# A change to a kernel

A Trainium2 kernel in raw Bass. Each change is traced through the code before it is run; then its result is given, and at the end why.

## The inputs

The reference program's inputs, by name, type and shape:

~~~text
x: float32 [8, 512, 256]
cond_1024: float32 [8, 256]
mask_BxS_bk1: bool [8, 512]
L0_cond_Wq: float32 [256, 256]
L0_cond_bq: float32 [256]
L0_cond_Wk: float32 [256, 256]
L0_cond_bk: float32 [256]
L0_cond_Wv: float32 [256, 256]
L0_cond_bv: float32 [256]
L0_cond_Wo: float32 [256, 256]
L0_cond_bo: float32 [256]
L0_cond_Wln1: float32 [256, 512]
L0_cond_bln1: float32 [512]
L0_cond_Wln2: float32 [256, 512]
L0_cond_bln2: float32 [512]
L0_cond_W1: float32 [256, 1024]
L0_cond_b1: float32 [1024]
L0_cond_W2: float32 [1024, 256]
L0_cond_b2: float32 [256]
L1_cond_W_mod: float32 [256, 1536]
L1_cond_b_mod: float32 [1536]
L1_cond_W_qkv: float32 [256, 3072]
L1_cond_W_out: float32 [1024, 256]
L1_cond_b_out: float32 [256]
L1_cond_W1: float32 [256, 1024]
L1_cond_b1: float32 [1024]
L1_cond_W2: float32 [1024, 256]
L1_cond_b2: float32 [256]
L2_cond_qkv_w: float32 [768, 256]
L2_cond_qkv_b: float32 [768]
L2_cond_proj_w: float32 [256, 256]
L2_cond_proj_b: float32 [256]
L2_cond_fc1_w: float32 [1024, 256]
L2_cond_fc1_b: float32 [1024]
L2_cond_fc2_w: float32 [256, 1024]
L2_cond_fc2_b: float32 [256]
L2_cond_ada_w: float32 [1536, 256]
L2_cond_ada_b: float32 [1536]
L3_cond_norm1_w: float32 [256]
L3_cond_norm1_b: float32 [256]
L3_cond_norm2_w: float32 [256]
L3_cond_norm2_b: float32 [256]
L3_cond_adaln1_W: float32 [256, 768]
L3_cond_adaln1_b: float32 [768]
L3_cond_adaln2_W: float32 [256, 768]
L3_cond_adaln2_b: float32 [768]
L3_cond_in_proj_W: float32 [256, 1024]
L3_cond_conv_w: float32 [512, 1, 4]
L3_cond_conv_b: float32 [512]
L3_cond_x_proj_W: float32 [512, 80]
L3_cond_dt_proj_W: float32 [16, 512]
L3_cond_dt_proj_b: float32 [512]
L3_cond_A_log: float32 [512, 32]
L3_cond_Dp: float32 [512]
L3_cond_out_proj_W: float32 [512, 256]
L3_cond_w1: float32 [256, 384]
L3_cond_w2: float32 [256, 384]
L3_cond_w3: float32 [384, 256]
~~~

## The kernel

This version passes the check below. Parts that the changes do not touch are left out, as marked.

~~~python
import concourse.bass as bass
from concourse import mybir
import math
from contextlib import ExitStack
from dataclasses import dataclass
FP32 = mybir.dt.float32
FP32R = mybir.dt.float32r
BF16 = mybir.dt.bfloat16
U8 = mybir.dt.uint8
ALU = mybir.AluOpType
ACT = mybir.ActivationFunctionType
AX = mybir.AxisListType
P = 128
B, T, D = 8, 512, 256
# ... lines 15 to 45 left out
        self.of = dict(zip(names, pool))
# ... lines 47 to 49 left out
    def at(self, name, n):
        return self.of[name], self.batch * self.each.get(name, 0) + n
# ... lines 52 to 122 left out
        self.S, self.ident, self.half, self.eps = S, ident, half, eps
# ... lines 124 to 132 left out
        S = self.S
# ... lines 134 to 139 left out
        S = self.S
# ... lines 141 to 147 left out
        S = self.S
# ... lines 149 to 154 left out
        S = self.S
# ... lines 156 to 162 left out
        S = self.S
# ... lines 164 to 204 left out
    def __init__(self, sb, S, cur, ident, ones, bank, columns, rows=None, diag=None):
        self.S, self.cur, self.ident, self.ones, self.bank, self.columns = S, cur, ident, ones, bank, columns
# ... lines 207 to 240 left out
def mlp_tensor(nc, pe, S, banks, hT, w1, w2, g, norm, ahead=None):
# ... lines 242 to 268 left out
class Modulation:
# ... lines 270 to 303 left out
    def load_rest(self, sp):
        self.load_x(sp, 1)
        self.load_w(sp, 1)
        self.load_x(sp, 2)
    def masks_out(self, sp):
        sp.wait_ge(self.s_mask, 4)
        for name, row in (("valid", self.v32), ("valid16", self.v16), ("bar16", self.bar), ("ones16", self.ones16)):
            sp.dma_start(self.io[name], row[:, :]).then_inc(self.s_mask_out, 16)
        sp.wait_ge(self.s_mask_out, 64)
    def constants(self, pool):
        nc, s_c = self.nc, self.s_consts
        nc.gpsimd.memset(self.ident[:, :], 0.0).then_inc(s_c, 1)
        pool.wait_ge(s_c, 1)
        nc.gpsimd.affine_select(out=self.ident[:, :], in_=self.ident[:, :], compare_op=ALU.not_equal, fill=1.0,
                                base=0, pattern=[[-1, P]], channel_multiplier=1).then_inc(s_c, 1)
        nc.gpsimd.memset(self.ones[:, :], 1.0).then_inc(s_c, 1)
        nc.gpsimd.memset(self.c["half"][:, :], -0.5).then_inc(s_c, 1)
        pool.wait_ge(s_c, 4)
    def silu(self, act):
        act.wait_ge(self.s_in, 64)
        self.nc.scalar.activation(self.scT[:, :, :], self.cT[:, :, :], ACT.Silu).then_inc(self.s_silu, 1)
    def fill(self, pe, m):
        n = m >= MOD1
        part = (self.FIRST, self.REST)[n]
        if m == part.start:
            pe.wait_ge(self.s_in, 64)
            pe.wait_ge(self.s_w[n], 16)
            if n:
                pe.wait_ge(self.s_silu, 1)
        for c in range(DC):
            last = self.nc.tensor.matmul(self.acc[n][:, m, :], self.w[:, c, m * P:(m + 1) * P],
                                         (self.scT if n else self.cT)[:, c, :], start=(c == 0), stop=(c == DC - 1))
        if m == part.stop - 1:
            last.then_inc(self.s_filled[n], 1)
    def step(self, instruction):
        instruction.then_inc(self.s_steps, 1)
        self.done += 1
    def columns(self, dve, n, scales):
        nc, mod = self.nc, self.mod
        part = slice((self.FIRST, self.REST)[n].start, (self.FIRST, self.REST)[n].stop)
        dve.wait_ge(self.s_filled[n], 1)
        self.step(nc.vector.tensor_tensor(mod[:, :, part].rearrange("p b m -> p m b"), self.acc[n][:, part, :],
                                          self.bias[:, part].unsqueeze(2).broadcast_to([P, part.stop - part.start, B]),
                                          ALU.add))
        dve.wait_ge(self.s_steps, self.done)
        for col in scales:
            self.step(nc.vector.tensor_scalar(mod[:, :, col:col + DC], mod[:, :, col:col + DC], 1.0, None, ALU.add))
        dve.wait_ge(self.s_steps, self.done)
    def first_columns(self, dve):
        self.columns(dve, 0, [MOD0, MOD0 + 2 * DC])
    def rest_columns(self, dve):
        nc, mod = self.nc, self.mod
        self.columns(dve, 1, [m + k * DC for m in (MOD1, MOD2, MOD3) for k in (1, 4)])
        for k in range(2):
            for c in range(DC):
                sh, sc = MOD3 + 3 * k * DC + c, MOD3 + (3 * k + 1) * DC + c
                n = k * DC + c
                self.step(nc.vector.scalar_tensor_tensor(mod[:, :, sh], mod[:, :, sc], self.nb[:, n:n + 1],
                                                         mod[:, :, sh], ALU.mult, ALU.add))
        dve.wait_ge(self.s_steps, self.done)
        for n in range(2 * DC):
            sc = MOD3 + (3 * (n // DC) + 1) * DC + n % DC
            self.step(nc.vector.tensor_scalar(mod[:, :, sc], mod[:, :, sc], self.nw[:, n:n + 1], None, ALU.mult))
    def mask_rows(self, dve):
        self.nc.vector.memset(self.ones16[:, :], 1.0).then_inc(self.s_mask, 1)
        dve.wait_ge(self.s_mask_in, 16)
        self.nc.vector.tensor_copy(self.v32[:, :], self.m8[:, :]).then_inc(self.s_mask, 1)
        self.nc.vector.tensor_copy(self.v16[:, :], self.m8[:, :]).then_inc(self.s_mask, 1)
        self.nc.vector.tensor_scalar(self.bar[:, :], self.m8[:, :], 1.0, 1e9, ALU.subtract,
                                     ALU.mult).then_inc(self.s_mask, 1)
def narrow_attention_layer(nc, consts, io, tag, mod0, eps, masked, pool_of, regions):
    ident, ones, mod = consts["ident"], consts["ones"], consts["mod"]
    x = consts["x"]
    gated = masked
    k_max = STACK + (1 if masked else 0)
    k_all = k_max + 2
    if masked:
        scale1, shift1, gate1, scale2, shift2, gate2 = DC, 0, 2 * DC, 4 * DC, 3 * DC, 5 * DC
    else:
        scale1, shift1, gate1, scale2, shift2, gate2 = 0, DC, None, 2 * DC, 3 * DC, None
# ... lines 384 to 390 stand in the diff
    GATES_AT = TILES + 6
    SUMS_AT = LEAD + (NG - 1) * GT + 8
    SPREADS_AT = (SUMS_AT + 4, SUMS_AT + 6, SUMS_AT + 8)
    AHEAD_AT_UP = 7
    QK_BANKS, V_BANKS, UP_BANKS, EARLY_MAX_BANK = (7, 6, 0, 1), (2, 3), (4, 5, 2, 3), 4
    RES_STEPS = 3 if gated else 2
    STATS_AT, SCALED_AT, FILLED_AT = LEAD + 10, LEAD + 14, TILES + 2
    SECOND_AT = 13
    JOINED = B - 1
    CUR_AT = LEAD + 6
    FIRST_ROWS_AT = GT + 4
    FIRST_QK_BANKS, FIRST_V_BANKS = (7, 6, 0, 1), (7, 6)
    if True:
        sb = Arena(nc, tag, regions)
        wq, wk, wv = (sb(f"w{n}", [P, DC, D], FP32) for n in "qkv")
        wo = sb("wo", [P, NG, D], FP32)
        w1 = sb("w1", [P, DC, MLP], FP32)
        w2 = sb("w2", [P, MC, D], FP32)
        bqk = sb("bqk", [P, 2 * DC], FP32)
        bv, bo, b2 = (sb(n, [P, D], FP32) for n in ("bv", "bo", "b2"))
        b1 = sb("b1", [P, MC], FP32)
        cur = sb("cur", [P, n_mod], FP32)
        qk = sb("qk", [P, 2 * DC, T], FP32)
        parts = sb("parts", [P, 2 * DC, SPLIT, T], BF16)
        qs = sb("q_stack", [k_all, H, T], BF16)
        ks = sb("k_stack", [k_all, H, T], BF16)
        va = sb("v_and_ones", [P, TT, H, 2 * HD], FP32)
        mx = sb("row_max", [P, NG, TT, GH], FP32)
        mrow = sb("max_rows", [GH, 2, T], BF16)
        probs = sb("probs", [P, SLOTS, T], FP32)
        oT = sb("oT", [P, NG, T], FP32)
        rec = sb("rec", [P, NG, TT, GH], FP32)
        rec_rep = sb("rec_rep", [P, NG, TT, GH, 2 * HD], FP32)
        sel_sum = sb("sel_sum", [P, GH], FP32)
        g = sb("g", [P, MC, T], FP32)
        tmp = sb("res_tmp", [P, 2, 2, D], FP32)
        pm = sb("q_valid", [P, T], FP32) if masked else None
        scratch = nc.dram_tensor(f"{tag}_parts_dram", (DC, 2, P, SPLIT, T), BF16, kind="Internal").ap()
# ... lines 429 to 435 stand in the diff
        max_bank = lambda n: bank[n % RING0] if n < LEAD else slot_bank(late_slot(n))
        pair = lambda n: psum[:, 4 - 2 * (n // 2 % 2):6 - 2 * (n // 2 % 2), :]
        sum_cols = lambda gg: bank[6][:, gg * TT * GH:(gg + 1) * TT * GH]
        S = Semaphores(pool_of, LN_SEMS + [
            "load", "ones", "ones_in", "zeroed", "sel", "late", "cur", "gate_diag", "gate_filled", "gate_rows", "qk_filled", "v_filled", "qk", "part1", "rest", "part2",
            "part3", "v", "parts_out0", "parts_out1", "parts_out2", "parts_out3", "stacks0", "stacks1", "valid_in",
            "mask_in", "max_filled", "max_taken", "maxT_filled", "max_part1", "max_part2", "max_rows", "st_filled",
            "exp", "av", "oT", "sum_filled", "rec", "rec_rep", "head_filled", "oT_norm", "y_filled", "res", "up_filled", "gelu",
            "down_filled", "mlp_out", "mlp_res"], {
            "cur_ahead": 1, "stats": 2 * TT, "aggr": 2 * TT, "var_eps": 2, "rstd": 2, "xn": 2 * TT, "hT_filled": 2 * DC,
            "hT": 2 * DC, "cur": 1, "gate_diag": 2 * DC, "gate_filled": 1, "gate_rows": 1, "qk_filled": 2 * DC,
            "v_filled": 2, "qk": 2 * DC, "part1": 2 * DC, "rest": 2 * DC, "part2": 2 * DC, "part3": 2 * DC, "v": 2,
            "parts_out0": 16, "parts_out1": 16, "parts_out2": 16, "parts_out3": 16, "stacks0": 16 * 2 * len(Q_PART),
            "stacks1": 16 * 2 * len(Q_PART), "valid_in": 16, "mask_in": 32, "max_filled": TILES, "max_taken": TILES,
            "maxT_filled": NG, "max_part1": NG, "max_part2": NG, "max_rows": 32 * NG, "st_filled": TILES // 2,
            "exp": TILES // 2, "av": TT * NG, "oT": NG, "sum_filled": 2, "rec": 2, "rec_rep": 2, "head_filled": NG,
            "oT_norm": NG, "y_filled": 2, "res": 2 * RES_STEPS, "up_filled": MC, "gelu": MC, "down_filled": 2,
            "mlp_out": 2, "mlp_res": 2 * RES_STEPS})
        norm = Norm(sb, S, ident, consts["half"], eps)
        hT, hT_mlp = sb("hT", [P, DC, T], FP32), sb("hT_mlp", [P, DC, T], FP32)
        ahead = NormAhead(norm, consts, sb, hT, mod0, n_mod, scale1, shift1)
        gates = Gates(sb, S, cur, ident, ones, bank[0], [gate1, gate2]) if gated else None
        LOADS, LATE = 6, 5 + GH
        def load(sp):
            for to, of in ((wq, "wq"), (wk, "wk"), (wv, "wv")):
                sp.dma_start(to[:, :, :], io[tag + of].rearrange("(c p) n -> p c n", p=P)).then_inc(S["load"], 16)
            sp.dma_start(bqk[:, 0:DC], io[tag + "bq"]).then_inc(S["load"], 16)
            sp.dma_start(bqk[:, DC:2 * DC], io[tag + "bk"]).then_inc(S["load"], 16)
            sp.dma_start(bv[:, :], io[tag + "bv"].unsqueeze(0).broadcast_to([P, D])).then_inc(S["load"], 16)
        def late_sync(sp):
            for to, of in ((w1, "w1"), (w2, "w2")):
                sp.dma_start(to[:, :, :], io[tag + of].rearrange("(c p) n -> p c n", p=P)).then_inc(S["late"], 16)
            for to, of in ((bo, "bo"), (b2, "b2")):
                sp.dma_start(to[:, :], io[tag + of].unsqueeze(0).broadcast_to([P, D])).then_inc(S["late"], 16)
            sp.dma_start(b1[:, :], io[tag + "b1"]).then_inc(S["late"], 16)
            sp.wait_ge(*S.at("zeroed", 1))
            wo_v = io[tag + "wo"].rearrange("(g j d) n -> j d g n", j=GH, d=HD)
            for j in range(GH):
                sp.dma_start(wo[j * 2 * HD:j * 2 * HD + HD, :, :], wo_v[j]).then_inc(S["late"], 16)
        def late_gpsimd(pool):
            nc.gpsimd.memset(wo[:, :, :], 0.0).then_inc(S["zeroed"], 1)
            nc.gpsimd.memset(sel_sum[:, :], 0.0).then_inc(S["sel"], 1)
            pool.wait_ge(*S.at("sel", 1))
            nc.gpsimd.affine_select(out=sel_sum[:, :], in_=sel_sum[:, :], compare_op=ALU.not_equal, fill=1.0,
                                    base=-HD, pattern=[[-2 * HD, GH]], channel_multiplier=1).then_inc(S["sel"], 1)
        def valid_sync(sp, b):
            if masked:
                sp.dma_start(pm[:, :], io["valid"][bass.ds(b, 1), :].broadcast_to([P, T])).then_inc(S["valid_in"], 16)
        def parts_out(sp, m):
            sp.wait_ge(*S.at("part3", m + 1))
            sp.dma_start(scratch[m // 2, m % 2, :, :, :], parts[:, m, :, :]).then_inc(S[f"parts_out{m}"], 16)
        def stack_in(sp, c, which):
            stack, part = ((qs, Q_PART), (ks, K_PART))[which]
            sp.wait_ge(*S.at(f"parts_out{2 * c + which}", 16))
            for s, p_ in enumerate(part):
                of = scratch[c, which, :, p_, :].rearrange("(h d) t -> d h t", d=HD)
                sp.dma_start(stack[s * HD:(s + 1) * HD, c * CH:(c + 1) * CH, :], of).then_inc(S[f"stacks{c}"], 16)
        def max_rows_in(sp, gg, done):
            sp.wait_ge(*S.at("max_part2", done))
            for k in range(2):
                sp.dma_start(qs[k_max + k:k_max + k + 1, gg * GH:(gg + 1) * GH, :],
                             mrow[:, k, :]).then_inc(S["max_rows"], 16)
            sp.wait_ge(*S.at("max_rows", 32 * done))
        def qkv_sync(sp, b):
            parts_out(sp, 0)
            if masked:
                row = lambda a: a[bass.ds(b, 1), :].unsqueeze(1).broadcast_to([1, H, T])
                sp.dma_start(qs[STACK:STACK + 1, :, :], row(io["valid16"])).then_inc(S["mask_in"], 16)
                sp.dma_start(ks[STACK:STACK + 1, :, :], row(io["bar16"])).then_inc(S["mask_in"], 16)
            parts_out(sp, 1)
            stack_in(sp, 0, 0)
            parts_out(sp, 2)
            parts_out(sp, 3)
            stack_in(sp, 0, 1)
            stack_in(sp, 1, 0)
            stack_in(sp, 1, 1)
            if masked:
                sp.wait_ge(*S.at("mask_in", 32))
            for c in range(DC):
                sp.wait_ge(*S.at(f"stacks{c}", 16 * 2 * len(Q_PART)))
# ... lines 516 to 743 left out
        def sync_batch(sp, b, F):
            more, more2, x_b = about(b)
# ... lines 746 to 749 left out
            if more:
# ... lines 751 to 753 left out
            if more:
# ... lines 755 to 759 left out
        def gpsimd_batch(pool, b, F):
            more, more2, x_b = about(b)
# ... lines 762 to 776 left out
        def vector_batch(dve, b, F):
            more, more2, x_b = about(b)
# ... lines 779 to 814 left out
            if more:
# ... lines 816 to 823 left out
            if more:
# ... lines 825 to 833 left out
            if more:
# ... lines 835 to 841 left out
                for k in range(2):
                    take_v(dve, k)
                part3(dve, 2)
                part3(dve, 3)
            if more2:
                ahead.vector(nc, dve, b + 2, 1)
            if more:
                for n in range(LEAD):
                    take_max(dve, n, LATER + n + 1)
                    if n == FIRST_ROWS_AT:
                        make_max_rows(dve, bank[EARLY_MAX_BANK], NG)
            if b + 1 >= JOINED:
                residual(nc, dve, S, bank[6:8], b2[:, :], gates.rows[:, 1, :] if gated else None, tmp, x_b, 1,
                         "down_filled")
            if F:
                F.vector_end(dve)
        def scalar_batch(act, b, F):
            more, more2, x_b = about(b)
            def head_out(gg):
                act.wait_ge(*S.at("av", TT * (gg + 1)))
                nc.scalar.activation(oT[:, gg, :], bank[7], ACT.Copy).then_inc(S["oT"], 1)
            for n in range(0, TILES, 2):
                act.wait_ge(*S.at("st_filled", n // 2 + 1))
                if n >= SLOTS:
                    act.wait_ge(*S.at("av", (n - SLOTS) // GH + 1))
                nc.scalar.activation(probs[:, n % SLOTS:n % SLOTS + 2, :], pair(n), ACT.Exp,
                                     scale=float(HD) ** -0.5).then_inc(S["exp"], 1)
                if n >= GT and n % GT == 2:
                    head_out(n // GT - 1)
                if F and n == FILLED_AT - LEAD + 2:
                    F.modulated(nc, act, bank[0:DC])
                if gated and n == GATES_AT - LEAD + 2:
                    if S.batch:
                        act.wait_ge(*S.at("mlp_res", 0))
                    gates.scalar(nc, act)
            head_out(NG - 1)
            if F:
                F.scalar_heads(act)
            if more:
                part1(act, 0)
                part1(act, 1)
                part2(act, 0)
            act.wait_ge(*S.at("cur", 1))
            norm.scalar(nc, act, 0, bank[4:4 + DC], hT_mlp, cur, scale2, shift2)
            if F:
                F.scalar_norm(act)
            if more:
                part2(act, 1)
                part1(act, 2)
                part1(act, 3)
            for j in range(MC):
                if j == 1 and more:
                    part2(act, 2)
                    part2(act, 3)
                if j == 1 and F:
                    F.scalar_gelu(act)
                act.wait_ge(*S.at("up_filled", j + 1))
                nc.scalar.activation(g[:, j, :], bank[UP_BANKS[j % 4]],
                                     ACT.Gelu_apprx_tanh if masked else ACT.Gelu,
                                     bias=b1[:, j:j + 1]).then_inc(S["gelu"], 1)
                if j + 1 == AHEAD_AT_UP and more2:
                    ahead.scalar(nc, act, 1, bank[0:DC])
                if j + 1 == AHEAD_AT_UP and F:
                    F.scalar_up(act)
            if b + 1 < JOINED:
                for k in range(2):
                    act.wait_ge(*S.at("down_filled", k + 1))
                    nc.scalar.activation(tmp[:, k, :, :].rearrange("p t n -> p (t n)"), bank[6 + k],
                                         ACT.Copy).then_inc(S["mlp_out"], 1)
            if F:
                F.scalar_end(act)
        def tensor_batch(pe, b, F):
            more, more2, x_b = about(b)
            def slot_free(pe, slot):
                of = slot - len(LATE_RING)
                rows = sum(rows_slot(gg) < of for gg in range(1, NG))
                if rows + 1 < NG and rows_slot(rows + 1) == of:
                    pe.wait_ge(*S.at("max_part2", rows + 1))
                elif of >= 0 or S.batch:
                    pe.wait_ge(*S.at("max_taken", of - rows + 1))
# ... lines 922 to 927 stand in the diff
                pe.wait_ge(*S.at("max_taken", GT * (gg + 1) - LEAD))
                slot_free(pe, rows_slot(gg))
                max_transposes(pe, gg, slot_bank(rows_slot(gg)))
            def scores_T(n):
                if n % GT == 0 and (n or S.batch):
                    pe.wait_ge(*S.at("max_rows", 32 * (n // GT)))
                if n >= 4:
                    pe.wait_ge(*S.at("exp", n // 2 - 1))
                for i in range(2):
                    gg, k, j = n // GT, n // GH % TT, n % GH + i
                    last = nc.tensor.matmul(pair(n)[:, i, :], ks[0:k_all, gg * GH + j, k * P:(k + 1) * P],
                                            qs[0:k_all, gg * GH + j, :], start=True, stop=True)
                last.then_inc(S["st_filled"], 1)
            def values(q):
                gg, k = q // TT, q % TT
                if k == 0 and gg:
                    pe.wait_ge(*S.at("oT", gg))
                if q == 0 and S.batch:
                    pe.wait_ge(*S.at("mlp_out", 0))
                pe.wait_ge(*S.at("exp", 2 * (q + 1)))
                for j in range(GH):
                    last = nc.tensor.matmul(bank[7][2 * HD * j:2 * HD * (j + 1), :],
                                            va[:, k, gg * GH + j, :], probs[:, (GH * q + j) % SLOTS, :],
                                            start=(k == 0), stop=(k == TT - 1))
                last.then_inc(S["av"], 1)
            def sums(groups):
                pe.wait_ge(*S.at("oT", groups[-1] + 1))
                for gg in groups:
                    for t in range(TT):
                        last = nc.tensor.matmul(sum_cols(gg)[:, t * GH:(t + 1) * GH],
                                                oT[:, gg, t * P:(t + 1) * P], sel_sum[:, :],
                                                start=True, stop=True)
                last.then_inc(S["sum_filled"], 1)
            def spread(gg):
                pe.wait_ge(*S.at("rec_rep", 1 if gg < NG - 1 else 2))
                if gg >= 2:
                    pe.wait_ge(*S.at("oT_norm", gg - 1))
                else:
                    pe.wait_ge(*S.at("max_taken", LATER))
                for t in range(TT):
                    rows = rec_rep[:, gg, t, :, :].rearrange("p j r -> p (j r)")
                    last = nc.tensor.transpose(bank[gg % 2][:, t * P:(t + 1) * P], rows, ident[:, :])
                last.then_inc(S["head_filled"], 1)
            def project_out(t, groups):
                for gg in groups:
                    last = nc.tensor.matmul(psum[:, 2 + t, 0:D], oT[:, gg, t * P:(t + 1) * P], wo[:, gg, :],
                                            start=(gg == 0), stop=(gg == NG - 1))
                return last
            for n in range(LEAD, TILES + GT + LEAD):
                if n < TILES:
                    late_scores(n)
                if n % GT == 2 and LEAD < n < TILES + GT:
                    max_rows(n // GT - 1)
                m = n - LEAD - 1
                if m >= 0 and m % 2 == 0 and m < TILES:
                    scores_T(m)
                if F and n == FILLED_AT:
                    pe.wait_ge(*S.at("max_taken", LATER))
                    F.transposes(nc, pe, ident, bank[0:DC])
                if gated and n == GATES_AT:
                    pe.wait_ge(*S.at("max_taken", LATER))
                    if F:
                        pe.wait_ge(*F.S.at("hT", DC))
                    gates.tensor(nc, pe)
                if n == SUMS_AT:
                    pe.wait_ge(*S.at("max_part2", NG - 1))
                    if b == 0:
                        pe.wait_ge(*S.at("sel", 2))
                    sums(range(NG - 1))
                if n in SPREADS_AT:
                    if gated and n == SPREADS_AT[0]:
                        pe.wait_ge(*S.at("gate_rows", 1))
                    if F and n == SPREADS_AT[0]:
                        pe.wait_ge(*F.S.at("hT", DC))
                    spread(SPREADS_AT.index(n))
                if m > GH and m % GH == 3 and m < TILES + GH:
                    values(m // GH - 1)
            pe.wait_ge(*S.at("exp", TILES // 2))
            pe.wait_ge(*S.at("oT_norm", NG - 1))
            if b == 0:
                pe.wait_ge(*S.at("late", 16 * LATE))
            project_out(0, range(NG - 1))
            pe.wait_ge(*S.at("rec", 1))
            sums((NG - 1,))
            for t in range(1, TT):
                project_out(t, range(NG - 1))
            spread(NG - 1)
            if more:
                project_qk(pe, 0)
            pe.wait_ge(*S.at("oT_norm", NG))
            for t in range(TT):
                last = project_out(t, (NG - 1,))
                if t % 2:
                    last.then_inc(S["y_filled"], 1)
            if more:
                for m in range(1, 2 * DC):
                    project_qk(pe, m)
                for k in range(2):
                    pe.wait_ge(*S.at("res", 1))
                    project_v(pe, k)
            if F:
                F.tensor_project(pe)
            norm.tensor(nc, pe, 0, bank[4:4 + DC])
            if F:
                F.tensor_norm(pe)
            pe.wait_ge(*S.at("hT", DC))
            for j in range(MC):
                if j in (2, 3):
                    if more:
                        pe.wait_ge(*S.at("v", j - 1))
                elif j >= 4:
                    pe.wait_ge(*S.at("gelu", j - 3))
                for c in range(DC):
                    last = nc.tensor.matmul(bank[UP_BANKS[j % 4]], w1[:, c, j * P:(j + 1) * P],
                                            hT_mlp[:, c, :], start=(c == 0), stop=(c == DC - 1))
                last.then_inc(S["up_filled"], 1)
                if j + 1 == AHEAD_AT_UP and more2:
                    pe.wait_ge(*S.at("qk", 2 * DC))
                    norm.tensor(nc, pe, 1, bank[0:DC])
                if j + 1 == AHEAD_AT_UP and F:
                    F.tensor_up(pe)
            pe.wait_ge(*S.at("gelu", MC))
            if F:
                F.tensor_down(pe)
            if more:
                pe.wait_ge(*S.at("qk", 2 * DC))
            if more2:
                pe.wait_ge(*S.at("hT", 2 * DC))
            early = 0
            for t in range(TT):
                for j in range(MC):
                    last = nc.tensor.matmul(bank[6 + t // 2][:, (t % 2) * D:(t % 2 + 1) * D],
                                            g[:, j, t * P:(t + 1) * P], w2[:, j, :],
# ... lines 1061 to 1067 stand in the diff
                        if early == FIRST_ROWS_AT:
                            pe.wait_ge(*S.at("max_taken", LATER + GT))
                            max_transposes(pe, 0, bank[EARLY_MAX_BANK])
                        early += 1
            if F:
                pe.wait_ge(*S.at("res", 2 * 2 * RES_STEPS))
                F.tensor_end(pe)
        def body(following):
            for part in (range(JOINED), range(JOINED, B)):
                F = following if part.stop == B else None
                with nc.Block() as block:
                    @block.sync
                    def _(sp):
                        for b in part:
                            S.batch = b - part.start
                            sync_batch(sp, b, F)
                    @block.gpsimd
                    def _(pool):
                        for b in part:
                            S.batch = b - part.start
                            gpsimd_batch(pool, b, F)
                    @block.vector
                    def _(dve):
                        for b in part:
                            S.batch = b - part.start
                            vector_batch(dve, b, F)
                    @block.scalar
                    def _(act):
                        for b in part:
                            S.batch = b - part.start
                            scalar_batch(act, b, F)
                    @block.tensor
                    def _(pe):
                        for b in part:
                            S.batch = b - part.start
                            tensor_batch(pe, b, F)
                S.batch = 0
                nc.all_engine_barrier(sems_to_clear=consts["all_sems"] if F else S.range)
        return first, alone, body
def wide_attention_layer(nc, consts, io, tag, mod0, eps, pool_of, regions):
    ident, ones, mod, x = consts["ident"], consts["ones"], consts["mod"], consts["x"]
    shift1, scale1, gate1, shift2, scale2, gate2 = (k * DC for k in range(6))
    n_mod = 6 * DC
    PAIRS = H // 2
    UNITS = PAIRS * TT
    LEAD = 2
    EARLY = UNITS - LEAD
    RING = 4
    SLOTS = 4
    LEAD_PAIRS = 2
    IN_LOOP = 3 * (PAIRS - LEAD_PAIRS)
    PROJ = 3 * PAIRS
    STATS_AT, SCALED_AT, AHEAD_AT_UNIT, GATES_AT = 21, 23, (25, 26), 28
    LEAD_AT_UP, NEXT_AT_UP = 4, 6
    NEXT_STATS_AT, NEXT_SCALED_AT, NEXT_AT_UNIT = 24, 25, (27, 28)
    JOINED = B - 1
    RES_STEPS = 3
    if True:
        sb = Arena(nc, tag, regions)
        wq, wk, wv = (sb(f"w{n}", [P, DC, INNER1], FP32) for n in "qkv")
        wo = sb("wo", [P, PAIRS, D], FP32)
        w1 = sb("w1", [P, DC, MLP], FP32)
        w2 = sb("w2", [P, MC, D], FP32)
        bo, b2 = (sb(n, [P, D], FP32) for n in ("bo", "b2"))
        b1 = sb("b1", [P, MC], FP32)
        cur = sb("cur", [P, n_mod], FP32)
        qT, kT = sb("qT", [P, RING, T], FP32), sb("kT", [P, RING, T], FP32)
        v = sb("v", [P, RING // 2, TT, 2 * P], FP32)
        neg_max, sums, rec = (sb(n, [P, SLOTS, 2], FP32) for n in ("neg_max", "sums", "rec"))
        probs = sb("probs", [P, SLOTS, 2, T], FP32)
        probs_T = sb("probs_T", [P, 2, 2, TT, T], FP32)
        oT = sb("oT", [P, PAIRS, T], FP32)
        g = sb("g", [P, MC, T], FP32)
        tmp = sb("res_tmp", [P, 2, 2, D], FP32)
        psum = consts["psum"]
        bank = [psum[:, n, :] for n in range(8)]
        S = Semaphores(pool_of, LN_SEMS + [
            "load", "late", "cur", "gate_diag", "gate_filled", "gate_rows", "proj_filled", "proj", "st_filled", "neg_max", "exp", "rec",
            "normed", "tr_filled0", "tr_filled1", "probs_T0", "probs_T1", "av", "oT", "y_filled", "res", "up_filled",
            "gelu", "down_filled"], {
# ... lines 1148 to 1252 left out
        def about(b):
            more = b + 1 < B
            return more, 1 if more else 0, x[:, b, :, :]
        def sync_batch(sp, b, F):
            more, n_mlp, x_b = about(b)
# ... lines 1258 to 1264 left out
        def gpsimd_batch(pool, b, F):
            more, n_mlp, x_b = about(b)
            for i in range(EARLY):
                if i == SCALED_AT - 1 and more:
# ... lines 1269 to 1274 left out
            if more:
# ... lines 1276 to 1283 left out
        def vector_batch(dve, b, F):
            more, n_mlp, x_b = about(b)
# ... lines 1286 to 1293 left out
            for u in range(UNITS):
# ... lines 1295 to 1306 left out
                if u == STATS_AT and more:
                    ahead.stats(nc, dve, b + 1, 0)
                if u == SCALED_AT and more:
# ... lines 1310 to 1326 left out
            if more:
# ... lines 1328 to 1332 left out
        def scalar_batch(act, b, F):
            more, n_mlp, x_b = about(b)
# ... lines 1335 to 1343 left out
            for u in range(UNITS):
# ... lines 1345 to 1357 left out
                if u in AHEAD_AT_UNIT and more:
# ... lines 1359 to 1368 left out
            if more:
# ... lines 1370 to 1385 left out
            if more:
# ... lines 1387 to 1390 left out
        def tensor_batch(pe, b, F):
            more, n_mlp, x_b = about(b)
# ... lines 1393 to 1420 left out
            for u in range(UNITS):
# ... lines 1422 to 1437 left out
                if pair:
                    values(pair - 1, t)
                if u in NEXT_AT_UNIT and F:
                    c = NEXT_AT_UNIT.index(u)
                    if c == 0:
                        pe.wait_ge(*S.at("proj", IN_LOOP))
                    else:
                        pe.wait_ge(*F.S.at("hT", c))
                    F.transpose(nc, pe, ident, c, bank[PROJ_BANK])
                if u in AHEAD_AT_UNIT and more:
                    c = AHEAD_AT_UNIT.index(u)
                    if c == 0:
                        pe.wait_ge(*S.at("proj", IN_LOOP))
                        pe.wait_ge(*S.at("xn", TT))
                    else:
                        pe.wait_ge(*S.at("hT", c))
                    for tt in range(TT):
                        last = nc.tensor.transpose(bank[PROJ_BANK][:, tt * P:(tt + 1) * P],
                                                   norm.xn[:, tt, c * P:(c + 1) * P], ident[:, :])
                    last.then_inc(S["hT_filled"], 1)
                if u == GATES_AT:
                    if more:
                        pe.wait_ge(*S.at("hT", DC))
                    elif F:
                        pe.wait_ge(*F.S.at("hT", DC))
                    else:
                        pe.wait_ge(*S.at("proj", IN_LOOP))
                    gates.tensor(nc, pe)
            pe.wait_ge(*S.at("oT", PAIRS - 2))
            if b == 0:
                pe.wait_ge(*S.at("late", 16 * 6))
            for t in range(2):
                project_out(t, range(PAIRS - 2))
            for k in range(TT):
                values(PAIRS - 1, k)
            for t in range(2, TT):
                project_out(t, range(PAIRS - 1))
            for t in range(2):
                project_out(t, range(PAIRS - 2, PAIRS - 1))
            pe.wait_ge(*S.at("oT", PAIRS))
            for t in range(TT):
                last = project_out(t, range(PAIRS - 1, PAIRS))
                if t % 2:
                    last.then_inc(S["y_filled"], 1)
            pe.wait_ge(*S.at("gate_rows", 1))
            if more:
                for m in range(IN_LOOP, PROJ):
                    if m >= IN_LOOP + 2:
                        pe.wait_ge(*S.at("proj", m - 1))
                    project(pair_of(m), m % 3, proj_bank(m))
            if F:
                F.tensor_project(pe)
            norm.tensor(nc, pe, n_mlp, bank[TR:TR + DC])
            if F:
                F.tensor_norm(pe)
            pe.wait_ge(*S.at("hT", (n_mlp + 1) * DC))
            for j in range(MC):
                if j >= 4:
                    pe.wait_ge(*S.at("gelu", j - 3))
                for c in range(DC):
                    last = nc.tensor.matmul(bank[UP_BANKS[j % 4]], w1[:, c, j * P:(j + 1) * P],
                                            hT_mlp[:, c, :], start=(c == 0), stop=(c == DC - 1))
                last.then_inc(S["up_filled"], 1)
                if j == LEAD_AT_UP and more:
                    pe.wait_ge(*S.at("proj", IN_LOOP + 2))
                    pe.wait_ge(*S.at("res", 2 * 3))
                    scores(0)
                if j == NEXT_AT_UP and F:
                    F.tensor_up(pe)
            pe.wait_ge(*S.at("gelu", MC))
            step = 0
            if F:
                F.tensor_down(pe)
            if more:
                scores(1)
                pe.wait_ge(*S.at("proj", PROJ))
            for t in range(TT):
                for j in range(MC):
                    last = nc.tensor.matmul(bank[6 + t // 2][:, (t % 2) * D:(t % 2 + 1) * D],
                                            g[:, j, t * P:(t + 1) * P], w2[:, j, :],
# ... lines 1518 to 1524 stand in the diff
                F.tensor_end(pe)
        def body(following):
            for part in (range(JOINED), range(JOINED, B)):
                F = following if part.stop == B else None
                with nc.Block() as block:
                    @block.sync
                    def _(sp):
                        for b in part:
                            S.batch = b - part.start
                            sync_batch(sp, b, F)
                    @block.gpsimd
                    def _(pool):
                        for b in part:
                            S.batch = b - part.start
                            gpsimd_batch(pool, b, F)
                    @block.vector
                    def _(dve):
                        for b in part:
                            S.batch = b - part.start
                            vector_batch(dve, b, F)
                    @block.scalar
                    def _(act):
                        for b in part:
                            S.batch = b - part.start
                            scalar_batch(act, b, F)
                    @block.tensor
                    def _(pe):
                        for b in part:
                            S.batch = b - part.start
                            tensor_batch(pe, b, F)
                S.batch = 0
                nc.all_engine_barrier(sems_to_clear=consts["all_sems"] if F else S.range)
        return first, body
def mamba_layer(nc, consts, io, tag, mod0, eps, store, pool_of, regions):
    ident, ones, mod, x = consts["ident"], consts["ones"], consts["mod"], consts["x"]
    shift1, scale1, gate1, shift2, scale2, gate2 = (k * DC for k in range(6))
    n_mod = 6 * DC
    PAD = TAPS - 1
    GROUPS = NS // NJ
    UNITS = 2 * GROUPS * IC
    OPS = TT * NJ
    DECAYS, HS, HCS, CS = 3, 3, 4, 4
    PAIRS_AHEAD = 6
    FILLED = 2
    DECAYED = DECAYS - 1
    STATS_AFTER, SCALED_AFTER = UNITS - 5, UNITS - 3
    SKEW = 2
    ROWS = DTL + 2 * NS
    dt_rows = (slice(0, DTL), slice(2 * NS, 2 * NS + DTL))
    c_rows = (slice(DTL, DTL + NS), slice(0, NS))
    b_rows = (slice(DTL + NS, DTL + 2 * NS), slice(NS, 2 * NS))
    x_cols = (slice(0, ROWS), slice(DTL, DTL + ROWS))
    half = lambda k: slice(HB * k, HB * (k + 1))
    def split(i):
        w, g, c = i // (GROUPS * IC), i // IC % GROUPS, i % IC
        return w, g, c
    if True:
        sb = Arena(nc, tag, regions)
        win = sb("win", [P, DC, 2 * DI], FP32)
        xpw = sb("xproj", [P, IC, DTL + ROWS], FP32)
        dtw = sb("dtw", [ROWS, DI], FP32)
        wout = sb("wout", [P, IC, D], FP32)
        w1, w2 = sb("w1", [P, DC, HID], FP32), sb("w2", [P, DC, HID], FP32)
        w3 = sb("w3", [P, HC, D], FP32)
        cw = sb("conv_w", [P, IC, TAPS], FP32)
        cb, dtb, dp = (sb(n, [P, IC], FP32) for n in ("conv_b", "dtb", "dp"))
        a_neg = sb("a_neg", [P, GROUPS, IC, 2], FP32)
        gather = sb("gather", [P, HB], FP32)
        cur = sb("cur", [P, n_mod], FP32)
        sz = sb("silu_z", [P, IC, T], FP32)
        y = sb("y", [P, IC, T], FP32)
        gate_rows = sb("gate_rows", [P, 2, D], FP32)
        dtx_T = sb("dtx_T", [P, 2, TT, DI], FP32)
        b_T = sb("b_T", [P, 2, TT, NS], FP32)
        dt_rep = sb("dt_rep", [P, 2, IC, 2, T], FP32)
        S = Semaphores(pool_of, LN_SEMS + [
            "zeroed", "load", "load_a", "a_neg", "gather", "late", "cur", "gate_diag", "gate_filled", "gate_rows", "pads", "in_filled", "in_taken", "tap0", "taps", "xs",
            "dc_filled", "dc", "bT_filled", "bT", "c_out", "dt_filled", "dt", "y_first", "y_init", "dtx",
            "dtxT_filled", "dtxT", "zero", "c_rep", "dtxB", "dtxB_pool", "decay", "bx_filled", "scan",
            "hc", "y_sum", "combine", "gated", "y_filled", "res", "up_filled", "silu", "prod", "down_filled"])
# ... lines 1605 to 2263 left out
~~~

## The check

Each version is built for the chip and then run in the instruction-level simulator with its race detector on. The run must end, and the outputs must be finite and agree with the reference within bounds. A version can fail by a data race, a semaphore race, a deadlock, NaN or inf, wrong values, a read of memory that it has not written, or a refusal by the build. The simulator fills memory that was never written with NaN and refuses most reads of bytes that still belong to an earlier tile.

## Change 1, to the kernel above

~~~diff
--- before.py
+++ after.py
@@ -384,7 +384,7 @@
     n_mod = 6 * DC if gated else 4 * DC
     TILES = H * TT
     GT = GH * TT
-    LEAD = 24
+    LEAD = 32
     LATER = TILES - LEAD
     SLOTS = 3 * GH
     CH = H // DC
@@ -429,7 +429,7 @@
         psum = consts["psum"]
         bank = [psum[:, n, :] for n in range(8)]
         RING0 = 4
-        LATE_RING = (6, 0, 1)
+        LATE_RING = (0, 6, 1)
         rows_slot = lambda gg: min(GT * (gg + 1) + 2, TILES - 1) - LEAD + gg
         late_slot = lambda n: n - LEAD + sum(n > GT * (gg + 1) + 2 for gg in range(1, NG))
         slot_bank = lambda slot: bank[LATE_RING[slot % len(LATE_RING)]]
@@ -922,6 +922,7 @@
             def late_scores(n):
                 if n == LEAD and S.batch:
                     pe.wait_ge(*S.at("mlp_out", -1))
+                    pe.wait_ge(*S.at("stacks1", 0))
                 slot_free(pe, late_slot(n))
                 scores(pe, n)
             def max_rows(gg):
@@ -1061,7 +1062,7 @@
                                             start=(j == 0), stop=(j == MC - 1))
                     if t % 2 and j == MC - 1:
                         last.then_inc(S["down_filled"], 1)
-                    if t and more:
+                    if more:
                         if early == 0:
                             stacks_ready(pe)
                         early_scores(pe, early, LATER)
@@ -1518,7 +1519,7 @@
                                             start=(j == 0), stop=(j == MC - 1))
                     if t % 2 and j == MC - 1:
                         last.then_inc(S["down_filled"], 1)
-                    if F and t and step < F.tensor_steps:
+                    if F and step < F.tensor_steps:
                         F.tensor_step(pe, step)
                         step += 1
             if F:
~~~

### Trace

1. The diff, hunk by hunk.
 - `LEAD = 24` becomes 32. It moves `LATER`, `rows_slot`, `late_slot`, `SUMS_AT`, `SPREADS_AT`, `STATS_AT`, `SCALED_AT`, `CUR_AT` and the scalar trip numbers.
 - `LATE_RING` goes from (6, 0, 1) to (0, 6, 1): PSUM banks of the late score tiles.
 - `late_scores` gains a wait on `stacks1`.
 - The narrow down projection drops `t` from `if t and more`, so early scores start at t = 0.
 - The wide down projection drops `t` for `F.tensor_step`.

2. Constants. `values` waits for `exp` 2*(q+1), so GH = 4. Three spreads plus `spread(NG - 1)` give NG = 4. Hence H = 16, GT = 16, TILES = 64, CH = 8. LATER goes from 40 to 32. The old 24 early tiles fit three t trips, which suggests MC = 8. Four trips now give 32, matching DVE's `for n in range(LEAD)`.

3. Slots. `rows_slot` gives 34-32+1 = 3, 50-32+2 = 20 and 63-32+3 = 34. `late_slot` gives 32→0, 34→2, 35→4, 50→19, 51→21, 63→33. No slot is used twice, and PE order is 34, rows 1, 35.

4. Does `slot_free` wait for the right reader?
 - Slot 3 has of = 0 and waits `max_taken` 1.
 - Slot 6 (n = 37) has of = 3 = `rows_slot(1)` and waits `max_part2` 1.
 - Slot 7 has of = 4, rows = 1 and waits 4; slot 4 held tile 35, the fourth late tile.
 - Slot 34 has of = 31, rows = 2 and waits 30; slot 31 held tile 61, the thirtieth.
 
 All agree.

5. Ring start against the early ring. Early tiles 28..31 sit in banks 0..3. Slot 0 is now bank 0 and waits `max_taken` -2, meaning early tile 29 is taken; tile 28 is covered. Slot 1 is bank 6, behind `mlp_out` -1 at n = LEAD. Slot 2 is bank 1 and waits 0, so everything early is taken. `scores_T(2)` at n = 35 writes banks 2 and 3 after that wait. With `S.batch` = 0 the all-engine barrier stands in front.

6. The last max rows. Slot 34 % 3 = 1 is bank 6, as old slot 42 % 3 = 0 was. `F.transposes` in banks 0 and 1 at n = 66 waits `max_taken` 32, so it meets no live rows. `sums` at n = 88 waits `max_part2` 3 before writing bank 6. The permutation keeps this layout.

7. `max_rows(1)` at n = 34 waits `max_taken` 32-32 = 0. Tiles 16..31 are all early; at batch k the value is 64k, which includes them. At batch 0 it is a wait for 0, satisfied at once, with the barrier before it. gg = 2 waits 16 (tile 47) and gg = 3 waits 32. The rows for `scores_T(16)`, (32), (48) at n = 49, 65, 81 are issued at 34, 50, 66. No cycle.

8. Stacks. Early tiles 0..31 are heads 0..7, chunk 0 only. Tile 32 is head 8, chunk 1. The new wait `S.at("stacks1", 0)` is the full total of earlier batches, 16*2*len(Q_PART) each, so every chunk 1 DMA has landed. The body of `stacks_ready` is left out; if it waits for chunk 0 alone, the new line covers the rest. For batch 0 `qkv_sync` itself waits for both chunks, though its use in the start code is unseen.

9. Does starting at t = 0 touch a busy bank? Before the loop PE waits `gelu` MC, `qk` 2*DC and, with more2, `hT` 2*DC. Banks 2..5 and 0, 1 are free, and down writes 6 and 7. At early = 20 (t = 2, j = 4) transposes go to bank 4, already read by gelu, after `max_taken` LATER+16; tiles 0..15 are then in `mx`. Can `stacks_ready` at t = 0 hang? The old wait stood before the first `down_filled` too, and nothing is signalled in t = 0, so the move removes no increment it could need.

10. Scalar trips. The gates trip is 70-32+2 = 40 and the filled trip 66-32+2 = 36, both even, so both run. PE issues `gates.tensor` at n = 70 (m = 37), before `scores_T(40)`, which scalar needs to reach its gates. `mlp_res` 0 is waited there; the Pool lines that increment it are left out. `sums` needs `oT` 3, hence `values(11)` at m = 51, n = 84 < 88. Closed.

11. `mx` and `qs` reuse. Next-batch writes to `mx[:, 1]` follow early scores, which PE issues after this batch's transposes and `max_part2`. New stacks follow `project_qk`, behind every `scores_T`.

12. Wide loop. `F.tensor_steps` and `tensor_step` are left out. `F.tensor_down` runs first, and `gelu` MC is waited. 32 slots suffice for 32 tiles if the step count follows LEAD. The mamba tail and the Vector lines at 779 to 841 are unseen.

13. No printed line yields a fault. The riskiest access is tile 32 reading chunk 1 of `qs` and `ks`, closed by the added `stacks1` wait, and next the bank 0 reuse, closed by `max_taken` -2. The remaining risk is a deadlock or race in hidden code tied to LEAD. The forecast is a pass.

Verdict before the run: it passes the check (chance of passing: 77 in 100).

### Result

The version passed the check. It also gave the right result on a Trainium2 chip.

## Why change 1 passed

A near version failed with a data race:

~~~text
RaceCondition: Single-core race (core 0)
READ(l0__k_stack_64) without proper synchronization with prior op WRITE(l0__k_stack_64) that updates body0_31 to 112, but this READ only waited on body0_31 >= 0 since its last clear or decrement (192 increments before that are not counted). The prior op is SDMA packets on HWDGE queue of SP (qSPDynamicHW) engines 0,1,2,3,4,5,6,7,8,9,10,11,12,13,14,15 (#89 on engine 0).
[cut]
~~~

From that version to this one:

~~~diff
--- before.py
+++ after.py
@@ -430,5 +430,5 @@
         bank = [psum[:, n, :] for n in range(8)]
         RING0 = 4
-        LATE_RING = (6, 0, 1)
+        LATE_RING = (0, 6, 1)
         rows_slot = lambda gg: min(GT * (gg + 1) + 2, TILES - 1) - LEAD + gg
         late_slot = lambda n: n - LEAD + sum(n > GT * (gg + 1) + 2 for gg in range(1, NG))
@@ -923,4 +923,5 @@
                 if n == LEAD and S.batch:
                     pe.wait_ge(*S.at("mlp_out", -1))
+                    pe.wait_ge(*S.at("stacks1", 0))
                 slot_free(pe, late_slot(n))
                 scores(pe, n)
~~~

The easiest place to break is the first late score tile. With `LEAD = 32` and GT = 16, tile 32 is head 8. CH = 8, so it reads chunk 1 of `qs` and `ks`, which `stack_in` fills by DMA. Tiles 0 to 31 need only chunk 0. The rule, from the message and the Trainium skill's DMA page, is that a read of DMA-written bytes must be ordered after the DMA's completion, which its full completion count shows. `pe.wait_ge(*S.at("stacks1", 0))` waits for 192 per earlier batch.

The near version lacks that line. Its race is a READ of `l0__k_stack_64` against an SP write that brings `body0_31` to 112, while the reader waited only for 0. The total of 192 gives six parts per stack. Q parts reach 96 and the first K part reaches 112, matching `stack_in(sp, 1, 1)`. The count alone would fit `stacks0` and `stack_in(sp, 0, 1)` too, and the mapping is not printed. The repair points to `stacks1`: of the lines that differ, only the added wait orders a read of the stacks, since the ring change alters PSUM banks alone. In the `LEAD = 24` kernel the order probably came from `scores_T(0)`: it waits for `max_rows` at n = 25, before tile 32, and `qkv_sync` makes SP wait for both stacks. With `LEAD = 32` that wait comes at n = 33, after tile 32. The calls in `sync_batch` that would confirm it are left out.

The ring change guards something else. With (6, 0, 1), slot 34 is bank 0, and `max_rows(3)` at n = 66 is followed by `F.transposes` into bank 0, waiting on `max_taken` but not on `max_part2`. With (0, 6, 1) the rows go to bank 6. The near run stopped at the stack race, so that overwrite is not run.

The trace in hindsight. The forecast was right. Step 8 decided it: tile 32 needs chunk 1, and the added wait covers every earlier increment of `stacks1`. The slot and wait values of steps 3, 4, 5, 7 and 10 recount correctly. Step 6 has one false inference: "waits `max_taken` 32, so it meets no live rows". `max_taken` counts score tiles taken, while the rows are released by `max_part2`; bank 6 is what keeps them apart, as the step's own slot sum shows. Step 2 guessed MC = 8. Steps 8, 9, 10 and 12 rested partly on unseen code: `stacks_ready`, Pool's `mlp_res` and `F.tensor_steps`. The pass shows no fault there in the simulator, and the chip gave the right result.

To carry over. When a lead count moves so that the first late tile reads a new chunk of a DMA-filled buffer, check that a wait for that chunk's full count precedes it. Recompute which bank each slot of a rotated ring takes, including the slots that hold something other than a score tile.
